# A change to a kernel

A Trainium2 kernel in raw Bass. Each change is traced through the code before it is run; then its result is given, and at the end why.

## The inputs

From the reference program:

~~~python
kernel_name = 'mk_perceiver_d2_seqx_r2_265d1f'
~~~

The reference program's inputs, by name, type and shape:

~~~text
x: float32 [16, 64, 512]
ctx_1024: float32 [16, 512, 512]
mask_1xSxS2_ff0: float32 [1, 64, 512]
mask_1x1xSxS2_fk1: float32 [1, 1, 64, 512]
L0_xattn_kernel_q: float32 [512, 512]
L0_xattn_bias_q: float32 [512]
L0_xattn_kernel_k: float32 [512, 512]
L0_xattn_bias_k: float32 [512]
L0_xattn_kernel_v: float32 [512, 512]
L0_xattn_bias_v: float32 [512]
L0_attn_conv_w: float32 [512, 4]
L0_attn_Wq: float32 [512, 256]
L0_attn_Wkg: float32 [512, 256]
L0_attn_Wv: float32 [512, 512]
L0_attn_Wg: float32 [512, 512]
L0_attn_bg: float32 [512]
L0_attn_Wout: float32 [512, 512]
L0_attn_aug_balance: float32 [256]
L0_ffn_weight: float32 [512, 512]
L0_ffn_bias: float32 [512]
L1_xattn_Wq: float32 [512, 512]
L1_xattn_bq: float32 [512]
L1_xattn_Wk: float32 [512, 512]
L1_xattn_bk: float32 [512]
L1_xattn_Wv: float32 [512, 512]
L1_xattn_bv: float32 [512]
L1_xattn_Wo: float32 [512, 512]
L1_xattn_bo: float32 [512]
L1_attn_Wq: float32 [512, 512]
L1_attn_bq: float32 [512]
L1_attn_Wk: float32 [512, 512]
L1_attn_bk: float32 [512]
L1_attn_Wv: float32 [512, 512]
L1_attn_bv: float32 [512]
L1_ffn_wi: float32 [2048, 512]
L1_ffn_bi: float32 [2048]
L1_ffn_wo: float32 [512, 2048]
L1_ffn_bo: float32 [512]
L1_ffn_lora_A: float32 [8, 16, 512]
L1_ffn_lora_B: float32 [8, 2048, 16]
L1_ffn_gate_w: float32 [8, 512]
L1_ffn_gate_b: float32 [8]
~~~

## The kernel

This version passes the check below. Parts that the changes do not touch are left out, as marked.

~~~python
from contextlib import ExitStack
import concourse.bass as bass
from concourse import mybir
F32 = mybir.dt.float32
F32R = mybir.dt.float32r
I32 = mybir.dt.int32
ALU = mybir.AluOpType
ACT = mybir.ActivationFunctionType
AX = mybir.AxisListType
P = 128
NI, NP, D = 16, 64, 512
NK = 512
C = D // P
KT = NK // P
ROWS = NI * NP
G = ROWS // P
PG = NP // G
N2 = ROWS // 512
EPS = 1e-5
GH, GDK, GDV = 16, 16, 32
GATE_NORM = 16.0
DECAY_CLAMP = 43.0
XH, XD = 16, 32
XPAIRS = XH // 2
FF, E, R = 2048, 8, 16
FT = FF // P
def after(engine, *ticks):
    for sem, value in ticks:
        engine.wait_ge(sem, value)
class Count:
    def __init__(self, sem, amount=1):
        self.sem, self.amount, self.n = sem, amount, 0
    def mark(self, ins):
        ins.then_inc(self.sem, self.amount)
        self.n += 1
        return (self.sem, self.n * self.amount)
    def now(self):
        return (self.sem, self.n * self.amount)
class Steps:
    def __init__(self, sem, per, first=0):
        self.sem, self.per, self.first = sem, per, first
    def mark(self, ins):
        ins.then_inc(self.sem, 1)
    def at(self, i, j=None):
        return (self.sem, i * self.per + self.first + (self.per if j is None else j))
def build(nc, a, out):
    ctx = ExitStack()
    names = [0]
    def sem(name):
        return ctx.enter_context(nc.semaphore(name))
    def sb(stack, name, shape, dt=F32):
        return stack.enter_context(nc.sbuf_tensor(name, shape, dt))
    pe, dve, act, pool, sp = nc.tensor, nc.vector, nc.scalar, nc.gpsimd, nc.sync
    with ctx:
        bank = ctx.enter_context(nc.psum_tensor("bank", [P, 8, 512], F32))
        X = sb(ctx, "X", [P, G, D])
        XT = sb(ctx, "XT", [P, C, ROWS])
        W = sb(ctx, "W", [P, 7, C, D])
# ... lines 59 to 62 left out
        def open_spare(tag):
            spare["stack"] = ExitStack()
            spare["W"] = sb(spare["stack"], f"W_{tag}", [P, 2, C, D])
        def slot(n):
            return W[:, n, :, :] if n < 7 else spare["W"][:, n - 7, :, :]
        open_spare("early")
        tpe, tdve, tact, tpool = (Count(sem(n)) for n in ("pe_done", "dve_done", "act_done", "pool_done"))
        def load(dst, src, name, engine=None):
            s = Count(sem(f"ld_{name}"), 16)
            return s.mark((engine or sp).dma_start(dst, src))
        def chain(count, engine, ins):
            t = count.mark(ins)
            after(engine, t)
            return t
        def v(ins):
            return chain(tdve, dve, ins)
# ... lines 79 to 82 left out
        def wload(n, name, dram=None, chunks=C, cols=D, lo=0):
            src = a[name] if dram is None else dram
            return load(slot(n)[:, 0:chunks, lo:lo + cols], src.rearrange("(c p) n -> p c n", p=P), f"{name}")
        s_vec = Count(sem("ld_vec"), 16)
        col = {}
        at = 0
# ... lines 89 to 95 left out
        def pcol(name, c):
            return vecT[:, col[name] + c:col[name] + c + 1]
        w_q0 = wload(0, "L0_xattn_kernel_q")
        w_k0 = wload(1, "L0_xattn_kernel_k")
        w_v0 = wload(2, "L0_xattn_kernel_v")
        chain(tpool, pool, pool.memset(ident[:], 0.0))
        id_ok = chain(tpool, pool, pool.affine_select(
            out=ident[:], in_=ident[:], compare_op=ALU.not_equal, fill=1.0, base=0,
            pattern=[[-1, P]], channel_multiplier=1))
# ... lines 105 to 108 left out
        def transpose_weight(src, dst, free_bank, scale=1.0):
            done = None
            for c in range(C):
                b = free_bank + c % 2
                if c >= 2:
                    after(pe, evac[c - 2])
                else:
                    evac = []
                for o in range(C):
# ... lines 118 to 122 left out
        def batch_of(T, i, n=1):
            return T.rearrange("f c (g i p) -> f c g i p", g=G, i=NI)[:, :, :, i, :]
        def layer_norm_T(stack, tag, order, x_ready, xn, quantise=None):
# ... lines 126 to 128 left out
            half = sb(stack, f"{tag}_half", [P, G])
            expo = tpool.mark(pool.memset(half[:], -0.5))
            after(dve, x_ready)
            for g in range(G):
# ... lines 133 to 138 left out
            after(pool, t, expo)
            t = tpool.mark(pool.tensor_tensor(rstd[:], rstd[:], half[:], ALU.pow))
            after(dve, t)
            normed = []
# ... lines 143 to 148 left out
            for g in range(G):
# ... lines 150 to 156 left out
                if order == "tile":
                    dst = XT[:, :, g * P:(g + 1) * P]
                    src = bank[:, b, :].rearrange("f (c r) -> f c r", c=C)
                else:
                    dst = XT[:].rearrange("f c (i p) -> f c i p", i=NI)[:, :, :, g * PG:(g + 1) * PG]
                    src = bank[:, b, :].rearrange("f (c i p) -> f c i p", c=C, i=NI)
                if g % 2:
                    after(act, t)
                    turned.append(tact.mark(act.copy(dst, src)))
                else:
                    after(dve, t)
                    turned.append(tdve.mark(dve.tensor_copy(dst, src)))
# ... lines 169 to 199 left out
        def bias_rows(stack, name, ready):
            row = sb(stack, f"row_{name}", [P, D])
            t = load(row[:], a[name].rearrange("(o n) -> o n", o=1).to_broadcast([P, D]), f"row_{name}")
            after(pool, t, *ready)
            for g in range(G):
                last = tpool.mark(pool.tensor_tensor(X[:, g, :], X[:, g, :], row[:], ALU.add))
            return last
        def l0_cross_attention():
            ph = ExitStack()
            with ph:
                raw = sb(ph, "raw", [P, 2, 2, KT, D])
                ctxT = sb(ph, "ctxT", [P, 2, C, NK])
                qT = sb(ph, "qT", [P, C, ROWS])
                q2T = sb(ph, "q2T", [P, C, ROWS])
# ... lines 214 to 218 left out
                def load_pair(j, u, step):
                    sp.dma_start(raw[:, u, :, :, :].rearrange("p b k f -> p (b k) f"),
                                 a["ctx_1024"].rearrange("(j b) (k p) f -> j p (b k) f", b=2, p=P)[j]
                                 ).then_inc(raw_s[u], 16)
# ... lines 223 to 234 left out
                    def take_q(m, n, psum, t, u):
                        dst = qT[:, m, n * 512:(n + 1) * 512]
                        after(dve, t)
                        return tdve.mark(dve.tensor_scalar(dst, psum, pcol("L0_xattn_bias_q", m), None, ALU.add))
                    q_ok = project_T(W[:, 0, :, :], XT, C, take_q, (w_q0, *xt_ok))
                    def take_q2(m, n, psum, t, u):
                        after(act, t)
                        return tact.mark(act.mul(q2T[:, m, n * 512:(n + 1) * 512], psum, -scale))
# ... lines 243 to 252 left out
                z = sb(ph, "z", [P, 2, NK])
                pT = sb(ph, "pT", [P, 2, KT, P])
                o = sb(ph, "o", [P, 2, D])
                qs = sb(ph, "qs", [P, 2, C, P])
# ... lines 257 to 261 left out
                staged = Steps(sem("a_staged"), 1)
                score = Steps(sem("a_score"), 1)
                masked = Steps(sem("a_masked"), 1)
                lowest = Steps(sem("a_lowest"), 1)
# ... lines 266 to 274 left out
                def turn_context(j, u, step, first=False):
                    after(pe, (raw_s[u], step * 16 + 16))
                    for r in range(8):
                        b, c = r // C, r % C
                        if not (first and r < 4):
                            after(pe, (ring_v if r % 2 == 0 else ring_a).at(j, (r - 4) // 2 + 1))
                        for k in range(KT):
                            ins = pe.transpose(bank[:, r % 4, k * P:(k + 1) * P],
                                               raw[:, u, b, k, c * P:(c + 1) * P], ident[:])
                        ring.mark(ins)
                        if r % 2 == 0:
                            after(dve, ring.at(j, r + 1))
                            ring_v.mark(dve.tensor_copy(ctxT[:, b, c, :], bank[:, r % 4, :]))
                        else:
                            after(act, ring.at(j, r + 1))
                            ring_a.mark(act.copy(ctxT[:, b, c, :], bank[:, r % 4, :]))
                def stage_q(j, u):
                    ring_q = pool.tensor_copy(qs[:, u, :, :], q2T[:, :, bass.ds(j * P, P)])
                    staged.mark(ring_q)
                def pair(j, u, step, more, load_more):
                    after(pe, ring_v.at(j), ring_a.at(j), staged.at(j))
                    for b in range(2):
                        for c in range(C):
                            ins = pe.matmul(bank[b * NP:(b + 1) * NP, 4, :], qs[:, u, c, b * NP:(b + 1) * NP],
                                            ctxT[:, b, c, :], start=(c == 0), stop=(c == C - 1))
                    score.mark(ins)
                    after(dve, score.at(j))
                    masked.mark(dve.scalar_tensor_tensor(out=z[:, u, :], in0=bank[:, 4, :], scalar=cneg[:, bass.ds(j, 1)],
                                                         in1=mask[:], op0=ALU.add, op1=ALU.add))
                    after(dve, masked.at(j))
                    lowest.mark(dve.tensor_reduce(low[:, u:u + 1], z[:, u, :], AX.X, ALU.min))
                    after(act, lowest.at(j))
                    expd.mark(act.activation(z[:, u, :], z[:, u, :], ACT.Exp, bias=low[:, u:u + 1], scale=-1.0,
                                             accum_out=total[:, u:u + 1]))
                    if more:
                        turn_context(j + 1, 1 - u, step + u)
                        after(pool, score.at(j))
                        stage_q(j + 1, 1 - u)
                    after(dve, expd.at(j))
# ... lines 314 to 316 left out
                    after(pe, normed.at(j))
                    for k in range(KT):
                        ins = pe.transpose(bank[:, 5, k * P:(k + 1) * P], z[:, u, k * P:(k + 1) * P], ident[:])
                    ptd.mark(ins)
                    after(act, ptd.at(j))
                    ptc.mark(act.copy(pT[:, u, :, :], bank[:, 5, :].rearrange("p (k r) -> p k r", k=KT)))
                    after(pe, ptc.at(j))
                    for b in range(2):
                        for k in range(KT):
                            ins = pe.matmul(bank[b * NP:(b + 1) * NP, 6, :], pT[:, u, k, b * NP:(b + 1) * NP],
                                            raw[:, u, b, k, :], start=(k == 0), stop=(k == KT - 1))
                    av.mark(ins)
                    if load_more:
# ... lines 330 to 350 left out
        def l0_gated_attention():
            ph = ExitStack()
            with ph:
# ... lines 354 to 359 left out
                V = sb(ph, "V", [P, G, D])
# ... lines 361 to 369 left out
                bg_in = load(bg[:], a["L0_attn_bg"].rearrange("(o n) -> o n", o=1).to_broadcast([P, D]), "bg", act)
                p_ = lambda ins: chain(tpool, pool, ins)
                p_(pool.memset(hmask[:], 1.0))
                p_(pool.memset(half[:], -0.5))
# ... lines 374 to 398 left out
                def take_qk(m, n, psum, t, u):
                    eng, cnt, cp = (dve, tdve, dve.tensor_copy) if u % 2 else (act, tact, act.copy)
                    after(eng, t)
                    return cnt.mark(cp(XT[:, m, n * 512:(n + 1) * 512], psum))
                qk_ok = project_T(W[:, 4, :, :], xb, 4, take_qk, (w_qk, w_kg, xb_ok))
                qk_ok = (qk_ok[-1], qk_ok[-2])
                flat = lambda ap: ap.rearrange("p c n -> p (c n)")
                b1, b2, b3 = (W[:, s, :, :].rearrange("p c n -> p (c n)") for s in range(3))
                def gate_chain():
# ... lines 408 to 411 left out
                    after(act, t)
                    a_ = lambda ins: chain(tact, act, ins)
                    a_(act.activation(b1, b1, ACT.Exp))
                    yield t
                    t = a_(act.activation(b1, b1, ACT.Ln, bias=1.0))
# ... lines 417 to 421 left out
                    after(act, t)
                    t = a_(act.activation(b2, flat(gt), ACT.Exp, scale=1.0 / GATE_NORM))
                    yield t
                    after(dve, t)
# ... lines 426 to 439 left out
                    after(act, t)
                    a_(act.activation(b1, flat(gt), ACT.Exp, scale=1.0 / GATE_NORM))
                    yield t
                    t = a_(act.activation(b3, flat(gt), ACT.Exp, scale=-1.0 / GATE_NORM))
                    yield t
                    after(dve, t)
# ... lines 446 to 456 left out
                for g in range(G):
                    for which in range(2):
# ... lines 459 to 467 left out
                        if which == 0:
                            after(act, t)
                            taken.append(tact.mark(act.copy(V[:, g, :], bank[:, b, :])))
                        else:
                            after(dve, t)
                            taken.append(tdve.mark(dve.tensor_tensor(sg[:, g, :], bank[:, b, :], bg[:], ALU.add)))
# ... lines 474 to 490 left out
                mom = sb(ph, "mom", [P, 2, GH])
                heads = lambda ap: ap.rearrange("p (h d) -> p h d", h=GH)
                over = lambda ap: ap.unsqueeze(2).broadcast_to([P, GH, GDV])
                stage = Steps(sem("b_stage"), 6)
                amm = Steps(sem("b_amm"), 5)
# ... lines 496 to 510 left out
                def stage_group(g):
                    g0 = bass.ds(g, 1)
                    if not (isinstance(g, int) and g == 0):
                        after(pool, amm.at(g - 1))
                    stage.mark(pool.tensor_copy(Ks[:].unsqueeze(2), Kd[:, :, g0, :]))
                    stage.mark(pool.tensor_copy(qks[:].unsqueeze(2), qk[:, :, g0, :]))
                    for q4 in range(4):
                        stage.mark(pool.tensor_tensor(
                            Qm[:, 4 * q4:4 * q4 + 4, :],
                            Qd[:, q4 // 2, g0, :].broadcast_to([P, 4, P]),
                            hmask[:, 4 * (q4 % 2):4 * (q4 % 2) + 4].unsqueeze(2).broadcast_to([P, 4, P]), ALU.mult))
# ... lines 522 to 543 left out
                def attend(g):
# ... lines 545 to 551 left out
                    after(dve, omm.at(g), sig.at(g))
                    def d_(j, ins):
                        chn.mark(ins)
                        after(dve, chn.at(g, j))
                    for own in range(4):
                        cut = lambda ap: ap.rearrange("p (q h d) -> p q h d", q=4, h=4)[:, :, own, :]
                        col0 = own * P + own * GDV
                        d_(1 + own, dve.tensor_tensor(cut(o[:]), bank[:, 0:4, col0:col0 + GDV], cut(wv[:]), ALU.add))
                    d_(5, dve.tensor_reduce(mom[:, 0, :], heads(o[:]), AX.X, ALU.add))
                    d_(6, dve.tensor_scalar(mom[:, 0, :], mom[:, 0, :], 1.0 / GDV, None, ALU.mult))
                    d_(7, dve.tensor_tensor(heads(o[:]), heads(o[:]), over(mom[:, 0, :]), ALU.subtract))
                    after(act, chn.at(g, 7))
                    sqr.mark(act.activation(sq[:], o[:], ACT.Square))
                    after(dve, sqr.at(g))
                    d_(8, dve.tensor_reduce(mom[:, 1, :], heads(sq[:]), AX.X, ALU.add))
                    d_(9, dve.tensor_scalar(mom[:, 1, :], mom[:, 1, :], 1.0 / GDV, EPS, ALU.mult, ALU.add))
                    after(pool, chn.at(g, 9))
                    rst.mark(pool.tensor_tensor(mom[:, 1, :], mom[:, 1, :], half[:], ALU.pow))
                    ynm.mark(dve.tensor_tensor(o[:], o[:], sg[:, bass.ds(g, 1), :].rearrange("p o d -> p (o d)"), ALU.mult))
                    after(dve, ynm.at(g, 1), rst.at(g))
                    ynm.mark(dve.tensor_tensor(heads(o[:]), heads(o[:]), over(mom[:, 1, :]), ALU.mult))
                def project(g):
                    after(pe, ynm.at(g))
                    for c in range(C):
                        ins = pe.transpose(bank[:, 6, c * P:(c + 1) * P], o[:, c * P:(c + 1) * P], ident[:])
                    ytm.mark(ins)
                    after(act, ytm.at(g))
                    ytc.mark(act.copy(yT[:], bank[:, 6, :].rearrange("f (c r) -> f c r", c=C)))
                    after(pe, ytc.at(g))
                    for c in range(C):
                        ins = pe.matmul(bank[:, 7, :], yT[:, c, :], slot(7)[:, c, :], start=(c == 0), stop=(c == C - 1))
                    prj.mark(ins)
                    after(dve, prj.at(g))
                    xg = X[:, bass.ds(g, 1), :].rearrange("p o d -> p (o d)")
                    xad.mark(dve.tensor_tensor(xg, xg, bank[:, 7, :], ALU.add))
                def group(g, more):
                    mix(g)
                    if more:
                        stage_group(g + 1)
                    if not (isinstance(g, int) and g == 0):
                        project(g - 1)
                    attend(g)
                stage_group(0)
                group(0, True)
                with nc.Fori(1, G - 1) as g:
                    group(g, True)
                group(G - 1, False)
                project(G - 1)
                return xad.at(G - 1)
        FP6_MAX, Q_EPS = 7.5, 1e-30
        MAGIC = 1.5 * 2.0 ** 23 / 8
        def quantise(src, scratch, amax, inv, ready):
            n = src.shape[1]
            blocks = src.rearrange("p g (b k) -> p (g b) k", k=32)
            nb = n * (D // 32)
            wide = lambda ap: ap.unsqueeze(2).broadcast_to([P, nb, 32])
            eb = scratch.rearrange("p (b k) -> p b k", k=32)
            flat_s = src.rearrange("p g d -> p (g d)")
            after(dve, *ready)
            v(dve.tensor_reduce(amax, blocks, AX.X, ALU.max, apply_absolute_value=True))
            v(dve.tensor_scalar(amax, amax, 1.0 / FP6_MAX, Q_EPS, ALU.mult, ALU.max))
            v(dve.reciprocal(inv, amax))
            v(dve.tensor_tensor(blocks, blocks, wide(inv), ALU.mult))
            v(dve.tensor_scalar(scratch.bitcast(I32), flat_s.bitcast(I32), 0x7F800000, None, ALU.bitwise_and))
            v(dve.tensor_scalar(scratch, scratch, 1.0, MAGIC, ALU.max, ALU.mult))
            v(dve.scalar_tensor_tensor(out=flat_s, in0=flat_s, scalar=-2.0 ** -21, in1=scratch, op0=ALU.add, op1=ALU.add))
            v(dve.tensor_tensor(flat_s, flat_s, scratch, ALU.subtract))
            return v(dve.tensor_tensor(blocks, blocks, wide(amax), ALU.mult))
        def l0_quantised_linear():
            ph = ExitStack()
            with ph:
                w_raw = wload(8, "L0_ffn_weight")
                xn = sb(ph, "xn3", [P, G, D])
                wdT = sb(ph, "wdT", [P, C, D])
                scratch = sb(ph, "qscratch", [P, 4 * D])
                amax = sb(ph, "amax", [P, 4 * D // 32])
                inv = sb(ph, "inv", [P, 4 * D // 32])
                for s, name in enumerate(("L1_xattn_Wq", "L1_xattn_Wk", "L1_xattn_Wv", "L1_xattn_Wo")):
                    w_x[name] = wload(s, name)
                wq_ok = quantise(slot(8), scratch[:], amax[:], inv[:], (w_raw,))
                after(pe, wq_ok)
                wd_ok, _ = transpose_weight(slot(8), wdT, 4)
                def q_rows(x, normed):
                    first = quantise(x[:, 0:4, :], scratch[:], amax[:], inv[:], (normed[3],))
                    second = quantise(x[:, 4:8, :], scratch[:], amax[:], inv[:], (normed[7],))
                    return [first] * 4 + [second] * 4
                xt_ok = layer_norm_T(ph, "n3", "tile", tdve.now(), xn, q_rows)
                b_ok = bias_rows(ph, "L0_ffn_bias", (xt_ok[2],))
                return add_rows(wdT, XT, (*xt_ok, wd_ok), b_ok)
        w_x = {}
        def l1_cross_attention():
            ph = ExitStack()
            with ph:
                raw = slot(4)
                PR = W[:, 5:7, :, :].rearrange("p s c n -> p (s c) n")
                qT = W[:, 1:3, :, :].rearrange("p s c n -> p (s c n)").rearrange("p (c n) -> p c n", c=C)
                Wkv = sb(ph, "Wkv", [P, 2, 2, C, D], F32R)
                ctxT = sb(ph, "ctxT4", [P, 2, C, NK], F32R)
                KTb = sb(ph, "KTb", [P, 2, C, NK], F32R)
                Vb = sb(ph, "Vb", [P, 2, KT, D], F32R)
                QB = sb(ph, "QB", [P, 2, XPAIRS, P], F32R)
                PT = sb(ph, "PT", [P, 2, 2, KT, 2, P], F32R)
                mask = sb(ph, "mask4", [P, NK])
                low = sb(ph, "low4", [P, XPAIRS])
                total = sb(ph, "total4", [P, XPAIRS])
                carrier = sb(ph, "carrier", [P, 2])
                scale = float(XD) ** -0.5
                raw_s = sem("raw4_in")
                def load_context(i):
                    sp.dma_start(raw[:], a["ctx_1024"].rearrange("i (k p) f -> i p k f", p=P)[i]).then_inc(raw_s, 16)
                load_context(0)
                m_in = [load(mask[h * NP:(h + 1) * NP, :], a["mask_1x1xSxS2_fk1"][0, 0], f"mask4_{h}", act) for h in range(2)]
                after(dve, *m_in)
                mask_ok = v(dve.tensor_scalar(mask[:], mask[:], 1e9, None, ALU.mult))
                qb_zero = tpool.mark(pool.memset(QB[:].bitcast(F32), 0.0))
                for n, name in enumerate(("L1_xattn_Wk", "L1_xattn_Wv")):
                    after(act, w_x[name])
                    t = tact.mark(act.copy(Wkv[:, 0, n, :, :], W[:, 1 + n, :, :]))
                    after(dve, t)
                    w_split = tdve.mark(dve.tensor_tensor(Wkv[:, 1, n, :, :], W[:, 1 + n, :, :],
                                                          Wkv[:, 0, n, :, :].bitcast(F32), ALU.subtract))
                xn = PR.rearrange("p j n -> p (j n)").rearrange("p (g d) -> p g d", g=G)
                xt_ok = layer_norm_T(ph, "n4", "batch", tdve.now(), xn)
                b_ok = bias_rows(ph, "L1_xattn_bo", (xt_ok[2],))
                def take_q(m, n, psum, t, u):
                    after(dve, t, w_split)
                    return tdve.mark(dve.tensor_scalar(qT[:, m, n * 512:(n + 1) * 512], psum,
                                                       pcol("L1_xattn_bq", m), -scale, ALU.add, ALU.mult))
                q_ok = project_T(W[:, 0, :, :], XT, C, take_q, (w_x["L1_xattn_Wq"], *xt_ok))
                oT = XT
                after(pe, w_split, q_ok[-1])
                AHEAD, USES = 12, 20
                ring = sem("c_ring")
                ring_a = sem("c_ring_a")
                ring_v = sem("c_ring_v")
                def use(i, k, fill, high, low_half, view=lambda x: x, bias=None, free=True):
                    b = bank[:, k % 4, :]
                    n = i * USES + (k + 1)
                    if free:
                        after(pe, (ring_v, i * USES + (k - 3)))
                    fill(b).then_inc(ring, 1)
                    after(act, (ring, n))
                    (act.copy(high, view(b)) if bias is None else
                     act.activation(high, b, ACT.Identity, bias=bias)).then_inc(ring_a, 1)
                    after(dve, (ring_a, n))
                    rounded = high.bitcast(F32)
                    (dve.tensor_tensor(low_half, view(b), rounded, ALU.subtract) if bias is None else
                     dve.scalar_tensor_tensor(out=low_half, in0=b, scalar=bias, in1=rounded, op0=ALU.add,
                                              op1=ALU.subtract)).then_inc(ring_v, 1)
                def out_of_ring(i, k):
                    return (ring_v, i * USES + (k + 1))
                def product(dst, stationary, moving, steps):
                    passes = [(s_, x, y) for s_ in range(steps) for x, y in ((0, 0), (0, 1), (1, 0))]
                    for n, (s_, x, y) in enumerate(passes):
                        ins = pe.matmul(dst, stationary(x, s_), moving(y, s_), start=(n == 0), stop=(n == len(passes) - 1))
                    return ins
                def context_T(i, k0, c, first=False):
                    def fill(b):
                        for k in range(KT):
                            ins = pe.transpose(b[:, k * P:(k + 1) * P], raw[:, k, c * P:(c + 1) * P], ident[:])
                        return ins
                    use(i, k0 + c, fill, ctxT[:, 0, c, :], ctxT[:, 1, c, :], free=not first)
                def keys_T(i, k0, m):
                    if m == 0:
                        after(pe, out_of_ring(i, k0 - 1))
                    use(i, k0 + m, lambda b: product(b, lambda h, c: Wkv[:, h, 0, c, m * P:(m + 1) * P],
                                                     lambda h, c: ctxT[:, h, c, :], C),
                        KTb[:, 0, m, :], KTb[:, 1, m, :], bias=pcol("L1_xattn_bk", m))
                def values(i, k0):
                    for k in range(KT):
                        use(i, k0 + k, lambda b, k=k: product(b, lambda h, c: ctxT[:, h, c, k * P:(k + 1) * P],
                                                              lambda h, c: Wkv[:, h, 1, c, :], C),
                            Vb[:, 0, k, :], Vb[:, 1, k, :])
                score = Steps(sem("c_score"), XPAIRS)
                lowest = Steps(sem("c_low"), XPAIRS)
                expd = Steps(sem("c_exp"), XPAIRS)
                recip = Steps(sem("c_recip"), XPAIRS)
                normed = Steps(sem("c_norm"), XPAIRS)
                qblk = Steps(sem("c_qblk"), 8)
                av = Steps(sem("c_av"), 1)
                avc_v = Steps(sem("c_avc_v"), 2)
                avc_a = Steps(sem("c_avc_a"), 2)
                def q_blocks(i):
                    for q4 in range(4):
                        r = slice(32 * q4, 32 * q4 + 32)
                        block = lambda h: QB[r, h, q4 // 2::2, NP * (q4 % 2):NP * (q4 % 2) + NP]
                        q_i = qT[r, :, bass.ds(i * NP, NP)]
                        if q4:
                            after(pool, qblk.at(i, 2 * q4))
                        qblk.mark(pool.tensor_copy(block(0), q_i))
                        after(pool, qblk.at(i, 2 * q4 + 1))
                        qblk.mark(pool.tensor_tensor(block(1), q_i, block(0).bitcast(F32), ALU.subtract))
                def softmax_tail(i, j):
                    after(dve, expd.at(i, j + 1))
                    recip.mark(dve.reciprocal(total[:, j:j + 1], total[:, j:j + 1]))
                    after(dve, recip.at(i, j + 1))
                    normed.mark(dve.tensor_scalar(PR[:, j, :], PR[:, j, :], total[:, j:j + 1], None, ALU.mult))
                def logits(i, j):
                    if j >= 2:
                        after(pe, lowest.at(i, j - 1))
                    score.mark(product(bank[:, 4 + j % 2, :], lambda h, _: QB[:, h, j, :],
                                       lambda h, _: KTb[:, h, j // 2, :], 1))
                    after(dve, score.at(i, j + 1))
                    if j >= 2:
                        softmax_tail(i, j - 2)
                    else:
                        dve.memset(carrier[:, j:j + 1], 0.0)
                    lowest.mark(dve.tensor_tensor_reduce(out=PR[:, j, :], in0=bank[:, 4 + j % 2, :], in1=mask[:], scale=1.0,
                                                         scalar=3.0e38, op0=ALU.add, op1=ALU.min,
                                                         accum_out=low[:, j:j + 1]))
                    after(act, lowest.at(i, j + 1))
                    expd.mark(act.activation(PR[:, j, :], PR[:, j, :], ACT.Exp, bias=low[:, j:j + 1], scale=-1.0,
                                             accum_out=total[:, j:j + 1]))
                def probabilities_T(i, k0, j):
                    after(pe, normed.at(i, j + 1))
                    def fill(b):
                        for k in range(KT):
                            ins = pe.transpose(b[:, k * P:(k + 1) * P], PR[:, j, k * P:(k + 1) * P], ident[:])
                        return ins
                    m = j // 2
                    use(i, k0 + j, fill, PT[:, m % 2, 0, :, j % 2, :], PT[:, m % 2, 1, :, j % 2, :],
                        view=lambda b: b.rearrange("p (k r) -> p k r", k=KT))
                def attend(i, k0, m):
                    after(pe, out_of_ring(i, k0 + 2 * m + 1))
                    return product(bank[:, 6 + m // 2, (m % 2) * 256:(m % 2) * 256 + 256],
                                   lambda h, k: Vb[:, h, k, m * P:(m + 1) * P],
                                   lambda h, k: PT[:, m % 2, h, k, :, :].rearrange("p j r -> p (j r)"), KT)
                def step(i, more, load_more):
                    after(pe, qblk.at(i), out_of_ring(i, 7))
                    k0 = AHEAD
                    if more:
                        after(pe, (raw_s, (i + 2) * 16))
                        context_T(i, k0, 0)
                        context_T(i, k0, 1)
                        logits(i, 0)
                        context_T(i, k0, 2)
                        logits(i, 1)
                        context_T(i, k0, 3)
                        if load_more:
                            after(sp, (ring, i * USES + (k0 + C)))
                            load_context(i + 2)
                        for m in range(C):
                            if m < C - 1:
                                logits(i, 2 * m + 2)
                                logits(i, 2 * m + 3)
                            else:
                                softmax_tail(i, XPAIRS - 2)
                                softmax_tail(i, XPAIRS - 1)
                                after(pool, score.at(i))
                                q_blocks(i + 1)
                            keys_T(i, k0 + C, m)
                        k0 += 8
                    else:
                        for j in range(XPAIRS):
                            logits(i, j)
                        softmax_tail(i, XPAIRS - 2)
                        softmax_tail(i, XPAIRS - 1)
                    for m in range(C + 1):
                        if m < C:
                            probabilities_T(i, k0, 2 * m)
                            probabilities_T(i, k0, 2 * m + 1)
                        if m == 1:
                            after(pe, out_of_ring(i, AHEAD - 1))
                        if m >= 1:
                            ins = attend(i, k0, m - 1)
                    av.mark(ins)
                    for q4 in range(4):
                        r = slice(32 * q4, 32 * q4 + 32)
                        src = bank[r, 6:8, :].rearrange("f b (m n) -> f (b m) n", m=2)[:, :, NP * q4:NP * q4 + NP]
                        src = src.rearrange("f m (g p) -> f m g p", g=G)
                        dst = batch_of(oT[r, :, :], i)
                        if q4 % 2:
                            after(act, av.at(i))
                            avc_a.mark(act.copy(dst, src))
                        else:
                            after(dve, av.at(i))
                            avc_v.mark(dve.tensor_copy(dst, src))
                    if more:
                        values(i, k0 + 8)
                after(pool, qb_zero, b_ok, q_ok[-1])
                q_blocks(0)
                after(pe, (raw_s, 16))
                for c in range(C):
                    context_T(0, 0, c, first=True)
                after(sp, (ring, C))
                load_context(1)
                for m in range(C):
                    keys_T(0, C, m)
                values(0, 8)
                with nc.Fori(0, NI - 2) as i:
                    step(i, True, True)
                step(NI - 2, True, False)
                step(NI - 1, False, False)
                after(dve, avc_v.at(NI - 1), avc_a.at(NI - 1))
                for c in range(C):
                    bv_ok = tdve.mark(dve.tensor_scalar(oT[:, c, :], oT[:, c, :], pcol("L1_xattn_bv", c), None, ALU.add))
                return add_rows(W[:, 3, :, :], oT, (bv_ok, w_x["L1_xattn_Wo"]), b_ok)
        def l1_linear_attention():
            ph = ExitStack()
            with ph:
                w_in = [wload(4 + n, f"L1_attn_W{'qkv'[n]}") for n in range(3)]
                bq = sb(ph, "bq5", [P, D])
                bq_in = load(bq[:], a["L1_attn_bq"].rearrange("(o n) -> o n", o=1).to_broadcast([P, D]), "bq5", act)
                wT = sb(ph, "wT5", [P, 3, C, D])
                kT = sb(ph, "kT5", [P, C, ROWS])
                vT = sb(ph, "vT5", [P, C, ROWS])
                V = sb(ph, "V5", [P, NI // 2, D])
                q = sb(ph, "q5", [P, D])
                qT = sb(ph, "qT5", [P, C, P])
                at = sb(ph, "at5", [P, P])
                block = sb(ph, "block5", [P, P])
                low = sb(ph, "low5", [P, 2])
                ext = sb(ph, "ext5", [P, 2, NI])
                scale = float(D) ** -0.5
                chain(tpool, pool, pool.memset(block[:], 0.0))
                for h in range(2):
                    blk_ok = chain(tpool, pool, pool.memset(block[h * NP:(h + 1) * NP, h * NP:(h + 1) * NP], 1.0))
                after(pe, *w_in)
                wt_ok = None
                for n in range(3):
                    wt_ok, _ = transpose_weight(W[:, 4 + n, :, :], wT[:, n, :, :], 4, scale=-1.0 if n == 0 else 1.0)
                    after(pe, wt_ok)
                load_mixture_out(wt_ok)
                after(dve, bq_in)
                v(dve.tensor_scalar(bq[:], bq[:], -1.0, None, ALU.mult))
                xt_ok = layer_norm_T(ph, "n5", "batch", tdve.now(), V[:])
                after(dve, vec_ok)
                def softmax_positions(T, m, bias_name, factor):
                    def take(_, n, psum, t, u):
                        after(act, t)
                        return tact.mark(act.activation(T[:, m, n * 512:(n + 1) * 512], psum, ACT.Identity,
                                                        bias=pcol(bias_name, m)))
                    return take
                def softmax_over_positions(T, m, ready, factor, slot):
                    seg = T[:, m, :].rearrange("f (i p) -> f i p", i=NI)
                    wide = ext[:, slot, :].unsqueeze(2).broadcast_to([P, NI, NP])
                    after(dve, *ready)
                    v(dve.tensor_reduce(ext[:, slot, :], seg, AX.X, ALU.max))
                    t = v(dve.tensor_tensor(seg, seg, wide, ALU.subtract))
                    after(act, t)
                    t = tact.mark(act.activation(T[:, m, :], T[:, m, :], ACT.Exp))
                    after(dve, t)
                    v(dve.tensor_reduce(ext[:, slot, :], seg, AX.X, ALU.add))
                    v(dve.reciprocal(ext[:, slot, :], ext[:, slot, :]))
                    if factor != 1.0:
                        v(dve.tensor_scalar(ext[:, slot, :], ext[:, slot, :], factor, None, ALU.mult))
                    return v(dve.tensor_tensor(seg, seg, wide, ALU.mult))
                after(pe, *xt_ok, wt_ok)
                taken = []
                soft = []
                u = 0
                for T, n_w, name, factor in ((vT, 2, "L1_attn_bv", 1.0), (kT, 1, "L1_attn_bk", scale)):
                    for m in range(C):
                        halves = []
                        for n in range(N2):
                            b = u % 4
                            if u >= 4:
                                after(pe, taken[u - 4])
                            for c in range(C):
                                ins = pe.matmul(bank[:, b, :], wT[:, n_w, c, m * P:(m + 1) * P],
                                                XT[:, c, n * 512:(n + 1) * 512], start=(c == 0), stop=(c == C - 1))
                            after(act, tpe.mark(ins))
                            taken.append(tact.mark(act.activation(T[:, m, n * 512:(n + 1) * 512], bank[:, b, :],
                                                                  ACT.Identity, bias=pcol(name, m))))
                            halves.append(taken[-1])
                            u += 1
                        soft.append(softmax_over_positions(T, m, halves, factor, m % 2))
                after(pe, soft[C - 1])
                rows = []
                for j in range(NI // 2):
                    b = 4 + j % 2
                    if j >= 2:
                        after(pe, rows[j - 2])
                    for c in range(C):
                        ins = pe.transpose(bank[:, b, c * P:(c + 1) * P], vT[:, c, j * P:(j + 1) * P], ident[:])
                    after(act, tpe.mark(ins))
                    rows.append(tact.mark(act.copy(V[:, j, :], bank[:, b, :])))
                oT = vT
                after(pe, soft[-1], taken[-1], *rows[-2:])
                after(dve, blk_ok)
                prev = None
                for j in range(NI // 2):
                    cols = slice(j * P, (j + 1) * P)
                    if prev is not None:
                        after(pe, prev["q"])
                    for c in range(C):
                        ins = pe.matmul(bank[:, 0, :], XT[:, c, cols], wT[:, 0, c, :], start=(c == 0), stop=(c == C - 1))
                    t = tpe.mark(ins)
                    after(dve, t)
                    if prev is not None:
                        after(dve, prev["qT"])
                    q_free = v(dve.tensor_tensor_reduce(out=q[:], in0=bank[:, 0, :], in1=bq[:], scale=1.0, scalar=3.0e38,
                                                        op0=ALU.add, op1=ALU.min, accum_out=low[:, 0:1]))
                    after(act, q_free)
                    t = tact.mark(act.activation(q[:], q[:], ACT.Exp, bias=low[:, 0:1], scale=-1.0, accum_out=low[:, 1:2]))
                    after(dve, t)
                    v(dve.reciprocal(low[:, 1:2], low[:, 1:2]))
# ... lines 949 to 982 left out
        def load_mixture_out(ready):
            after(sp, ready)
            src = a["L1_ffn_wo"].rearrange("(c p) f -> c p f", p=P)
            for c in range(C):
                w_m.append(load(slot(4 + c).rearrange("p c n -> p (c n)"), src[c], f"ffn_wo_{c}"))
        def l1_mixture():
            ph = ExitStack()
            with ph:
# ... lines 991 to 1007 left out
                BT = sb(ph, "BT", [P, FF])
                AT = sb(ph, "AT", [P, C, P])
# ... lines 1010 to 1014 left out
                S = sb(ph, "S6", [P, G, E])
                T = sb(ph, "T6", [P, G, E])
# ... lines 1017 to 1021 left out
                spread = sb(ph, "spread", [2 * E, 2, P])
                p_ = lambda ins: chain(tpool, pool, ins)
                rank_ok = p_(pool.iota(rank[:], pattern=[[-1, E]], base=E, channel_multiplier=0,
                                       allow_small_or_imprecise_dtypes=True))
# ... lines 1026 to 1052 left out
                z_ok = tpe.mark(ins)
                wide = lambda ap: ap.unsqueeze(2).broadcast_to([P, G, E])
                ranks = rank[:].unsqueeze(1).broadcast_to([P, G, E])
                after(dve, t, ld[3], rank_ok)
# ... lines 1057 to 1060 left out
                after(act, t)
                t = tact.mark(act.activation(S[:], S[:], ACT.Exp))
                after(dve, t)
                v(dve.tensor_reduce(m1[:], S[:], AX.X, ALU.add))
# ... lines 1065 to 1086 left out
                def turn(parts, dst):
                    nonlocal u
                    b = u % 4
                    if u >= 4:
                        after(pe, evac[u - 4])
                    for k, part in enumerate(parts):
                        ins = pe.transpose(bank[:, b, k * P:(k + 1) * P], part, ident[:])
                    after(act, tpe.mark(ins))
                    evac.append(tact.mark(act.copy(dst, bank[:, b, :])))
                    u += 1
# ... lines 1097 to 1122 left out
                def hidden(n, f, u):
                    b = u % 4
                    cols = slice(n * 512, (n + 1) * 512)
                    if u >= 4:
                        after(pe, relu2[u - 4])
                    for c in range(C):
                        pe.matmul(bank[:, b, :], wiT[:, c, f * P:(f + 1) * P], XT[:, c, cols], start=(c == 0), stop=False)
                    t = tpe.mark(pe.matmul(bank[:, b, :], BT[:, f * P:(f + 1) * P], z1[:, cols], start=False, stop=True))
                    after(act, t)
                    if u >= 2:
                        after(act, joined[u - 2])
                    relu1.append(tact.mark(act.activation(h1[:, u % 2, :], bank[:, b, :], ACT.Relu, bias=pcol("L1_ffn_bi", f))))
                def second(n, f, u):
                    b = u % 4
                    cols = slice(n * 512, (n + 1) * 512)
                    after(pe, relu1[u])
                    t = tpe.mark(pe.matmul(bank[:, b, :], BT[:, f * P:(f + 1) * P], z2[:, cols], start=False, stop=True,
                                           skip_group_check=True))
                    after(dve, t)
                    if u >= 2:
                        after(dve, produced[u - 2])
                    relu2.append(v(dve.tensor_scalar(h2[:, u % 2, :], bank[:, b, :], pcol("L1_ffn_bi", f), 0.0, ALU.add, ALU.max)))
                    joined.append(tdve.mark(dve.tensor_tensor(h2[:, u % 2, :], h2[:, u % 2, :], h1[:, u % 2, :], ALU.add)))
# ... lines 1146 to 1170 left out
        def store(x_ok):
            after(sp, x_ok, *w_m)
            s_out = Count(sem("st_out"), 16)
            for i in range(NI):
                t = s_out.mark(sp.dma_start(out[i].rearrange("(g p) f -> p g f", p=PG), X[i * PG:(i + 1) * PG, :, :]))
            after(sp, t)
# ... lines 1177 to 1187 left out
LAST = 6
_INS = ['x', 'ctx_1024', 'mask_1xSxS2_ff0', 'mask_1x1xSxS2_fk1',
# ... lines 1190 to 1196 left out
def kernel(**inputs):
# ... lines 1198 to 1203 left out
    for name in _INS:
        arr = _np.ascontiguousarray(inputs[name])
        arrays[f"in_{name}_dram"] = arr
        aps[name] = nc.dram_tensor(f"in_{name}_dram", arr.shape, _mybir.dt.from_np(arr.dtype),
                                   kind="ExternalInput").ap()
    out = nc.dram_tensor("out_0_dram", (NI, NP, D), F32, kind="ExternalOutput").ap()
# ... lines 1210 to 1213 left out
~~~

## The check

Each version is built for the chip and then run in the instruction-level simulator with its race detector on. The run must end, and the outputs must be finite and agree with the reference within bounds. A version can fail by a data race, a semaphore race, a deadlock, NaN or inf, wrong values, a read of memory that it has not written, or a refusal by the build. The simulator fills memory that was never written with NaN and refuses most reads of bytes that still belong to an earlier tile.

## Change 1, to the kernel above

~~~diff
--- before.py
+++ after.py
@@ -654,12 +654,14 @@
                 mask = sb(ph, "mask4", [P, NK])
                 low = sb(ph, "low4", [P, XPAIRS])
                 total = sb(ph, "total4", [P, XPAIRS])
-                carrier = sb(ph, "carrier", [P, 2])
+                carrier = sb(ph, "carrier", [P, 4])
                 scale = float(XD) ** -0.5
                 raw_s = sem("raw4_in")
                 def load_context(i):
                     sp.dma_start(raw[:], a["ctx_1024"].rearrange("i (k p) f -> i p k f", p=P)[i]).then_inc(raw_s, 16)
                 load_context(0)
+                zero_ok = tpool.mark(pool.memset(carrier[:], 0.0))
+                after(act, zero_ok)
                 m_in = [load(mask[h * NP:(h + 1) * NP, :], a["mask_1x1xSxS2_fk1"][0, 0], f"mask4_{h}", act) for h in range(2)]
                 after(dve, *m_in)
                 mask_ok = v(dve.tensor_scalar(mask[:], mask[:], 1e9, None, ALU.mult))
@@ -717,11 +719,10 @@
                     use(i, k0 + m, lambda b: product(b, lambda h, c: Wkv[:, h, 0, c, m * P:(m + 1) * P],
                                                      lambda h, c: ctxT[:, h, c, :], C),
                         KTb[:, 0, m, :], KTb[:, 1, m, :], bias=pcol("L1_xattn_bk", m))
-                def values(i, k0):
-                    for k in range(KT):
-                        use(i, k0 + k, lambda b, k=k: product(b, lambda h, c: ctxT[:, h, c, k * P:(k + 1) * P],
-                                                              lambda h, c: Wkv[:, h, 1, c, :], C),
-                            Vb[:, 0, k, :], Vb[:, 1, k, :])
+                def value_rows(i, k0, k):
+                    use(i, k0 + k, lambda b: product(b, lambda h, c: ctxT[:, h, c, k * P:(k + 1) * P],
+                                                     lambda h, c: Wkv[:, h, 1, c, :], C),
+                        Vb[:, 0, k, :], Vb[:, 1, k, :])
                 score = Steps(sem("c_score"), XPAIRS)
                 lowest = Steps(sem("c_low"), XPAIRS)
                 expd = Steps(sem("c_exp"), XPAIRS)
@@ -777,35 +778,36 @@
                                    lambda h, k: Vb[:, h, k, m * P:(m + 1) * P],
                                    lambda h, k: PT[:, m % 2, h, k, :, :].rearrange("p j r -> p (j r)"), KT)
                 def step(i, more, load_more):
-                    after(pe, qblk.at(i), out_of_ring(i, 7))
+                    act.activation(carrier[:, 3:4], carrier[:, 2:3], ACT.Exp)
+                    for k in range(KT):
+                        value_rows(i, KT + C, k)
+                        if k == 0:
+                            after(pe, qblk.at(i), out_of_ring(i, 7))
+                        logits(i, k)
                     k0 = AHEAD
                     if more:
                         after(pe, (raw_s, (i + 2) * 16))
-                        context_T(i, k0, 0)
-                        context_T(i, k0, 1)
-                        logits(i, 0)
-                        context_T(i, k0, 2)
-                        logits(i, 1)
-                        context_T(i, k0, 3)
+                        for c in range(C):
+                            context_T(i, k0, c)
                         if load_more:
                             after(sp, (ring, i * USES + (k0 + C)))
                             load_context(i + 2)
-                        for m in range(C):
-                            if m < C - 1:
-                                logits(i, 2 * m + 2)
-                                logits(i, 2 * m + 3)
-                            else:
-                                softmax_tail(i, XPAIRS - 2)
-                                softmax_tail(i, XPAIRS - 1)
-                                after(pool, score.at(i))
-                                q_blocks(i + 1)
-                            keys_T(i, k0 + C, m)
+                    logits(i, 4)
+                    logits(i, 5)
+                    if more:
+                        keys_T(i, k0 + C, 0)
+                    logits(i, 6)
+                    logits(i, 7)
+                    if more:
+                        after(pool, score.at(i))
+                        q_blocks(i + 1)
+                        keys_T(i, k0 + C, 1)
+                    softmax_tail(i, XPAIRS - 2)
+                    softmax_tail(i, XPAIRS - 1)
+                    if more:
+                        keys_T(i, k0 + C, 2)
+                        keys_T(i, k0 + C, 3)
                         k0 += 8
-                    else:
-                        for j in range(XPAIRS):
-                            logits(i, j)
-                        softmax_tail(i, XPAIRS - 2)
-                        softmax_tail(i, XPAIRS - 1)
                     for m in range(C + 1):
                         if m < C:
                             probabilities_T(i, k0, 2 * m)
@@ -826,8 +828,6 @@
                         else:
                             after(dve, av.at(i))
                             avc_v.mark(dve.tensor_copy(dst, src))
-                    if more:
-                        values(i, k0 + 8)
                 after(pool, qb_zero, b_ok, q_ok[-1])
                 q_blocks(0)
                 after(pe, (raw_s, 16))
@@ -837,7 +837,6 @@
                 load_context(1)
                 for m in range(C):
                     keys_T(0, C, m)
-                values(0, 8)
                 with nc.Fori(0, NI - 2) as i:
                     step(i, True, True)
                 step(NI - 2, True, False)
~~~

### Trace

1. The hunks in order.
   - `carrier` grows from `[P, 2]` to `[P, 4]`. `zero_ok` is a pool memset of it, counted on `pool_done`, and `after(act, zero_ok)` follows.
   - `values` (four ring uses) becomes `value_rows` (one use).
   - `step` gains an unmarked ACT `Exp` from carrier column 2 to column 3, then four pairs of `value_rows(i, 8, k)` and `logits(i, k)`. The wait on `qblk` and ring use 7 moves behind the first value row. Context, logits 4 to 7, `q_blocks`, keys and tails are reordered around banks 0-3 and 4/5.
   - `values(i, k0 + 8)` at the end of `step` is removed.
   - `values(0, 8)` before the loop is removed.

2. Ring numbering. `use` waits for `(ring, i*20 + k + 1)`, so fills must be issued in exactly that order. The prologue now makes uses 0-7, leaving the count at 8.
   - Step 0: values 8-11 give counts 9-12, context 12-15 gives 13-16, keys 16-19 give 17-20, probabilities 20-27 give 21-28.
   - Step 1: value row 0 expects 20+8+1 = 29, the next number.
   - Step 7 opens expecting 149; step 6 ended at 120+28 = 148.
   - Step 14 (`more`, no load) ends at 280+28 = 308. Step 15 opens at 300+9 = 309, its values end at 312, and probabilities with `k0 = 12` run 313 to 320.

   Every count is contiguous.

3. Ring banks. Value row 0 fills bank 0 after `ring_v >= i*20 + 5`. In step 0 that is key use 4, the last user of bank 0. In step 1 it is 25, which is old use 24, also bank 0. Since 20 is divisible by 4, the match repeats. DVE waits for `ring_a` before each `ring_v` increment, so both readers of the bank have finished.

4. Could value rows read `ctxT` too early or too late? `keys_T` with m = 0 makes PE wait for `out_of_ring(i, k0 - 1)`, the last context use, in both the prologue and the steps. Value rows follow on PE. The overwriting copies of `context_T(i, 12..15)` wait for `ring` from fills issued after all four value rows. The Trainium skill's TensorE page states that matmuls complete in program order, so those reads are over.

5. `Vb` has one buffer. The last reader is `attend(i-1, ..., 3)`; the new writers wait for `ring` from value fills behind it on PE, the same order as before. The reader in this step is covered by `if m == 1: after(pe, out_of_ring(i, AHEAD - 1))`, value row 3, at count `i*20 + 12`. That also holds in step 15, whose values are its own.

6. Does `logits(i, 0)` meet unready operands? The wait `after(pe, qblk.at(i), out_of_ring(i, 7))` sits after value row 0 and before logits 0. At i = 0 it asks `qblk >= 8` and `ring_v >= 8`: all of `QB`, all keys. At i = 7 it asks 64 and 148, the latter the final probability use, later than the keys. Value row 0 itself touches neither `QB` nor `KTb`.

7. Overwrites of `KTb` and `QB`. Logits j reads `KTb` row j // 2. Keys 0 comes after logits 5, and keys 1 to 3 after logits 7; the evacuations wait for the key fills, so all reads of the row are finished. Pool waits for `score.at(i)`, (i+1)*8, after all eight logits are issued, before `q_blocks(i + 1)`. The next logits wait for that batch's `qblk` total.

8. Banks 4 and 5, `PR`, `low`, `total`. Logits 2 waits for `lowest.at(i, 1)`, logits 7 for `lowest.at(i, 6)`: the prior user of each bank. For j = 0 and 1, PE passed `normed.at(i-1, 8)` in the previous probabilities, which follows the old `lowest` and `expd`. Rewriting `PR[:, j, :]` waits for a score behind its old transposes. `total` is rewritten by ACT only behind the new `lowest`, which DVE issues after the old `normed`. Tails 0 to 5 ride in logits 2 to 7, and 6 and 7 are explicit, so `normed` advances by eight each step.

9. Is there a cycle?
   - ACT sees value copy 0, exp 0, value copy 1, exp 1, and so on; DVE sees the matching residuals and minima.
   - Tail j-2 waits for an exp issued two logits earlier.
   - Each cross-engine wait points to an instruction emitted earlier.
   - SP waits for `ring >= i*20 + 16`, the fourth context fill, before reloading `raw`; PE waits for `(i+2)*16` before reading it, as the load order supplies.

   No wait looks forward, including in the two peeled steps.

10. Banks 6 and 7. Could removal of the trailing `values` drop protection for the `avc` copies? The value uses still come after those copies on both ACT and DVE, at the start of the next step. PE waits for later `ring_v` counts before `attend`, and each such count includes a `ring_a` wait. Both engines are strict FIFO according to the Trainium skill's PSUM page. The copies are finished.

11. The carrier. Column 2 is zeroed by pool; ACT waits for `zero_ok` before any activation, so no unwritten read occurs, and Exp of 0 is finite. Column 3 is never read. DVE's memsets write columns 0 and 1: DVE waits for the `Wkv` copy tick `t`, which ACT issues after waiting for `zero_ok`, so pool's write comes first. Repeated column 3 writes are on one FIFO queue with full ring round trips between. The operands are fp32 SBUF `[P, 1]` slices, legal for ACT.

12. Might the early pool memset hit bytes in use by the former phase? Within this phase's tensors `carrier` starts after 32+16+16+16+8+16+2 KiB, about 106 KiB. `l0_quantised_linear` prints about 33 KiB plus small tensors, a row and possibly a 16 KiB spare, so it does not reach that far. For older phases, pool's preceding `bias_rows` waited for `xt_ok[2]`, a DVE tick behind the gated attention's last `xad`, itself behind its PE and ACT work. The neighbouring `QB` memset has the same pool history. Part of `layer_norm_T` is left out, but its marks on `turned` are printed. `pool_done` simply gains one count, carried by `Count`. Growth is 8 bytes per partition.

13. Names. `value_rows` takes `k` as an argument, so its lambdas bind properly, and both calls of `values` are removed. `fill` runs immediately.

14. Weighing: no fault was found. The riskiest new access is value row 0 issued before the `qblk` and ring 7 wait; it is closed by its own `after(pe, (ring_v, i * USES + (k - 3)))` and by the earlier wait in `keys_T`. Next is the carrier read, closed by `after(act, zero_ok)`. The forecast is a pass, with a small residue for the omitted allocations.

Verdict before the run: it passes the check (chance of passing: 90 in 100).

### Result

The version passed the check.

## Why change 1 passed

A near version produced NaN or inf:

~~~text
NonfiniteError: dt.float32@carrier_set+2:[[3, 128], [1, 1]]_acted has 128 nonfinite elements, 100%
~~~

From that version to this one:

~~~diff
--- before.py
+++ after.py
@@ -655,5 +655,5 @@
                 low = sb(ph, "low4", [P, XPAIRS])
                 total = sb(ph, "total4", [P, XPAIRS])
-                carrier = sb(ph, "carrier", [P, 3])
+                carrier = sb(ph, "carrier", [P, 4])
                 scale = float(XD) ** -0.5
                 raw_s = sem("raw4_in")
@@ -779,5 +779,5 @@
                                    lambda h, k: PT[:, m % 2, h, k, :, :].rearrange("p j r -> p (j r)"), KT)
                 def step(i, more, load_more):
-                    act.activation(carrier[:, 2:3], carrier[:, 2:3], ACT.Exp)
+                    act.activation(carrier[:, 3:4], carrier[:, 2:3], ACT.Exp)
                     for k in range(KT):
                         value_rows(i, KT + C, k)
~~~

The easiest place to break was the warm-up `Exp` that opens every `step`. The line `act.activation(carrier[:, 3:4], carrier[:, 2:3], ACT.Exp)` keeps it right. Pool zeroes the whole carrier once, ACT waits through `after(act, zero_ok)`, and no later line writes column 2: the DVE memsets in `logits` reach only columns 0 and 1. Each of the 16 executions therefore computes exp(0) = 1 into column 3, which nothing reads.

The near version had a three-column carrier and read and wrote `carrier[:, 2:3]`. Its result fed the next step: 1, about 2.72, about 15.2, about 3.8 million, then overflow of fp32 on the fifth execution (i = 4). The message fits: `carrier_set+2` with row pitch 3 is column 2, and all 128 partitions are nonfinite. The message does not print the iteration; the fifth follows from this count.

The deciding rule comes from the code's arithmetic and the message: an operation repeated in place composes with itself, and the check rejects a nonfinite activation result on the way even if no output uses it. The reordered values are held by contiguous ring counts, by the bank wait on `ring_v`, and by `out_of_ring(i, AHEAD - 1)` before `attend`.

The trace in hindsight. The forecast was right. Step 11 decided the place the near run exposes: column 2 is zeroed, exp(0) is finite, column 3 is never read. It did not spell out that in-place repetition would overflow, and step 14 ranked value row 0 as the riskier access. The recounts hold: 148 then 149, 308 then 309, probabilities 313 to 320 in the last step, `qblk` 64 at i = 7, and 106 KiB before `carrier`. Step 12 rested partly on left-out allocations and on an inferred order from older phases; the simulator pass settles that doubt for the checker only. The pass also agrees with steps 2 to 10 on ring counts, reuse and absence of a cycle; behaviour on a chip is not run.

To carry over. When a dummy activation is added to a loop to warm a table, check whether its output is its own next input, and iterate the function over the real trip count, since this check rejects an overflow even in an unused column.
